# A change to a kernel

A Trainium2 kernel in raw Bass. Each change is traced through the code before it is run; then its result is given, and at the end why.

## The inputs

From the reference program:

~~~python
kernel_name = 'mk_rec_standalone_d1_rec_r8_3a41ec'
~~~

The reference program's inputs, by name, type and shape:

~~~text
r_x: float32 [512, 32, 128]
r_noise: float32 [512, 32, 8]
L0_rec_ln1_w: float32 [128]
L0_rec_ln1_b: float32 [128]
L0_rec_ln2_w: float32 [128]
L0_rec_ln2_b: float32 [128]
L0_rec_Wq: float32 [4, 128, 32]
L0_rec_Wk: float32 [4, 128, 32]
L0_rec_Wv: float32 [4, 128, 32]
L0_rec_Wo: float32 [128, 128]
L0_rec_bo: float32 [128]
L0_rec_Wr: float32 [128, 8]
L0_rec_br: float32 [8]
L0_rec_Wn: float32 [128, 8]
L0_rec_bn: float32 [8]
L0_rec_Wsk: float32 [128, 1]
L0_rec_bsk: float32 [1]
L0_rec_W1: float32 [8, 128, 512]
L0_rec_b1: float32 [8, 512]
L0_rec_W2: float32 [8, 512, 128]
L0_rec_b2: float32 [8, 128]
~~~

## The kernel

This version passes the check below. Parts that the changes do not touch are left out, as marked.

~~~python
from contextlib import ExitStack
import concourse.bass as bass
from concourse import mybir
ALU = mybir.AluOpType
ACT = mybir.ActivationFunctionType
AX = mybir.AxisListType
F32 = mybir.dt.float32
F32R = mybir.dt.float32r
BF16 = mybir.dt.bfloat16
U32 = mybir.dt.uint32
P = 128
EPS = 1e-5
NEG = -1e30
def wait(eng, sem, value):
    if not (isinstance(value, int) and value <= 0):
        eng.wait_ge(sem, value)
def build(nc, x, noise, ln1_w, ln1_b, ln2_w, ln2_b, Wq, Wk, Wv, Wo, bo, Wr, br, Wn, bn, Wsk, bsk,
          W1, b1, W2, b2, out):
    B, T, C = x.shape
    H, _, HS = Wq.shape
    E, _, HF = W1.shape
    K = 2
    N = B * T
    J = 4
    G = J * P
    NG = N // G
    NB = P // T
    CH = HF // P
    MG = K * N // G + E
    ER = N + G
    RW = 132
    LW = 96
    NL = 2 * E + 1
    FAR = 1 << 24
    BLANKS = 5
    SCALE = float(C) ** -0.5
    assert C == P and HS == 32 and T == 32 and H * HS == C and NG % 4 == 0 and MG % 4 == 0
    xt = x.rearrange("b t c -> (b t) c").rearrange("(n p) c -> p n c", p=P)
    noise_t = noise.rearrange("b t e -> (b t) e").rearrange("(n p) e -> p n e", p=P)
    out_t = out.rearrange("b t c -> (b t) c").rearrange("(n p) c -> p n c", p=P)
    rows = nc.dram_tensor("expert_rows", [E * ER + BLANKS * G, RW], F32, kind="Internal").ap()
    results = nc.dram_tensor("expert_results", [K * N, C], F32, kind="Internal").ap()
    results_t = results.rearrange("(k n p) c -> p k n c", k=K, p=P)
    wsplit1 = nc.dram_tensor("split_weights1", [E * P, 2 * HF + CH], F32, kind="Internal").ap()
    wsplit2 = nc.dram_tensor("split_weights2", [E * P, 2 * HF + 1], F32, kind="Internal").ap()
    ctx = ExitStack()
    with ctx:
        def sb(name, shape, dt=F32):
            return ctx.enter_context(nc.sbuf_tensor(name, shape, dt))
        def sem(name):
            return ctx.enter_context(nc.semaphore(name))
        ident = sb("ident", [P, P])
        before = sb("before", [P, P], BF16)
        ones = sb("ones", [P, P], BF16)
        zeros = sb("zeros", [P, P])
        filler = sb("filler", [P, 2 * P], BF16)
        causal = sb("causal", [P, T])
        in_batch = sb("in_batch", [P, NB, T])
# ... lines 59 to 68 left out
        one = sb("one", [P, 1])
        xres = sb("xres", [P, N // P, C])
        noise_sb = sb("noise_sb", [P, N // P, E])
        gates = sb("gates", [P, N // P, K])
        keep = sb("keep", [P, N // P])
        gdiff = sb("gdiff", [P, N // P])
        gexp = sb("gexp", [P, N // P])
        gden = sb("gden", [P, N // P])
        gfirst = sb("gfirst", [P, N // P])
        gsecond = sb("gsecond", [P, N // P])
        fill = sb("fill", [P, E])
        stats = sb("stats", [P, 2, J, 6])
        moments = sb("moments", [P, 2, J, 2])
# ... lines 82 to 88 left out
        z1 = sb("z1", [P, 2, J, C])
        z2 = sb("z2", [P, 2, J, C])
# ... lines 91 to 111 left out
        top = sb("top", [P, J, 8])
# ... lines 113 to 121 left out
        token = sb("token", [P, K, J])
        pay = sb("pay", [P, 2, K, J, RW])
# ... lines 124 to 144 left out
        blank = sb("blank", [P, J, RW])
# ... lines 146 to 155 left out
        hhi = sb("hhi", [P, CH, G], F32R)
        hlo = sb("hlo", [P, CH, G], F32R)
        yT = sb("yT", [C, G])
        yin = [hhi[:, 0:K], hhi[:, K:2 * K], hlo[:, 0:K], hlo[:, K:2 * K]]
        yin = [y.rearrange("p k (j c) -> p k j c", c=C).bitcast(F32) for y in yin]
        half = z1
        fin = z2
        xg = [pay[:, i // 2, i % 2] for i in range(4)]
        yrow = [(z1, z2)[i // 2][:, i % 2] for i in range(4)]
        ps = ctx.enter_context(nc.psum_tensor("ps", [P, 8, 512], F32))
# ... lines 166 to 182 left out
        s_blank_word = sem("blank_word")
        s_blank_out = sem("blank_out")
        s_pay_zeroed = sem("pay_zeroed")
# ... lines 186 to 210 left out
        s_x1_made = sem("x1_made")
# ... lines 212 to 215 left out
        s_route = sem("route")
# ... lines 217 to 224 left out
        s_table = sem("table")
        s_fill_u = sem("fill_u")
        s_gate_exp = sem("gate_exp")
        s_gate = sem("gate")
        s_pads_out = sem("pads_out")
        s_zeros_set = sem("zeros_set")
        s_results_zeroed = sem("results_zeroed")
        s_e_in0 = sem("e_in0")
        s_e_in1 = sem("e_in1")
        s_e_in2 = sem("e_in2")
# ... lines 235 to 243 left out
        s_words_kept = sem("words_kept")
# ... lines 245 to 255 left out
        s_yrow_copied = sem("yrow_copied")
        s_res_out0 = sem("res_out0")
        s_res_out1 = sem("res_out1")
        s_res_out2 = sem("res_out2")
        s_res_out3 = sem("res_out3")
        s_f_in0 = sem("f_in0")
        s_f_in1 = sem("f_in1")
        s_f_in2 = sem("f_in2")
        s_f_in3 = sem("f_in3")
        s_f_half = sem("f_half")
        s_f_made = sem("f_made")
        s_f_out0 = sem("f_out0")
        s_f_out1 = sem("f_out1")
        x_in, sent = [s_x_in0, s_x_in1], [s_sent0, s_sent1]
        w1_in, w2_in = [s_w1_in0, s_w1_in1, s_w1_in2, s_w1_in3], [s_w2_in0, s_w2_in1, s_w2_in2, s_w2_in3]
        e_in = [s_e_in0, s_e_in1, s_e_in2, s_e_in3]
        res_out = [s_res_out0, s_res_out1, s_res_out2, s_res_out3]
        f_in, f_out = [s_f_in0, s_f_in1, s_f_in2, s_f_in3], [s_f_out0, s_f_out1]
        Y_BANKS = (4, 7)
        NORM = 7
        ROUTE = 18
        SENT = 16 * K * J
        CONSTS = 16 * 11
        TABLE = 16
        pay_u = pay[:].bitcast(U32)
        blank_u = blank[:].bitcast(U32)
        def pair(n, par, per):
            if isinstance(n, int):
                return (n // 2) * per
            return n * (per // 2) - par * (per // 2)
        def quad(n, slot, per):
            if isinstance(n, int):
                return (n // 4) * per
            return n * (per // 4) - slot * (per // 4)
        def blocks(eng, body):
            eng.wait_ge(s_table, TABLE)
            used = eng.value_load(blocks_more[0:1, 0:1], min_val=0, max_val=MG - 4) + 4
            for i in range(4):
                body(i, i)
            with eng.Fori(4, MG - 3, 4) as i:
                with eng.If(i < used):
                    for d in range(4):
                        body(i + d, d)
            return used
        def tiles(a, n):
            return a[:, bass.ds(n * J, J), :]
        def tile(a, n, j):
            return a[:, bass.ds(n * J + j, 1), :]
        def pipeline(eng, step):
            for t in range(-2, 5):
                step(t, t % 2)
            with eng.Fori(5, NG - 4, 2) as t:
                step(t, 1)
                step(t + 1, 0)
            for t in range(NG - 3, NG + 3):
                step(t, t % 2)
        def apart(eng, *waits):
            known = [(q, v if isinstance(v, int) else eng.to_reg(v)) for q, v in waits]
            if not all(isinstance(v, int) for _, v in known):
                eng.wait_ge(s_pool_consts, 1)
            for q, v in known:
                wait(eng, q, v)
        def live(n):
            return not isinstance(n, int) or 0 <= n < NG
        def splits(t):
            at = {**{e - 2: e for e in range(4)}, **{NG - 7 + e: e for e in range(4, E)}}
            return at.get(t) if isinstance(t, int) else None
        def has(i):
            return not isinstance(i, int) or i >= 0
        def upto(n):
            return min(n, NG) if isinstance(n, int) else n
        block = ctx.enter_context(nc.Block())
        @block.sync
        def _(sp):
            def load_x(n, par):
                apart(sp, (s_z1, n - 1))
                sp.dma_start(tiles(xres, n), xt[:, bass.ds(n * J, J), :]).then_inc(x_in[par], 16)
            def zero_results(n):
                sp.dma_start(results[bass.ds(n * K * G, K * G), :].rearrange("(p r) c -> p r c", p=P),
                             zeros[:].unsqueeze(1).to_broadcast([P, K * J, C])).then_inc(s_results_zeroed, 16)
            load_x(0, 0)
            load_x(1, 1)
            sp.dma_start(norm1[:, 0:1], ln1_w.unsqueeze(1)).then_inc(s_consts_in, 16)
            sp.dma_start(norm1[:, 1:2], ln1_b.unsqueeze(1)).then_inc(s_consts_in, 16)
            sp.dma_start(norm2[:, 0:1], ln2_w.unsqueeze(1)).then_inc(s_consts_in, 16)
            sp.dma_start(norm2[:, 1:2], ln2_b.unsqueeze(1)).then_inc(s_consts_in, 16)
            sp.dma_start(wq[:], Wq.rearrange("h c s -> c h s")).then_inc(s_consts_in, 16)
            sp.dma_start(wk[:], Wk.rearrange("h c s -> c h s")).then_inc(s_consts_in, 16)
# ... lines 344 to 351 left out
            sp.dma_start(brouter[:, E:2 * E], bn.partition_broadcast(P)).then_inc(s_biases_in, 16)
            sp.dma_start(brouter[:, 2 * E:NL], bsk.partition_broadcast(P)).then_inc(s_biases_in, 16)
            sp.dma_start(noise_sb[:], noise_t).then_inc(s_noise_in, 16)
            sp.wait_ge(s_zeros_set, 1)
            with sp.Fori(2, NG - 1, 2) as n:
                load_x(n, 0)
                zero_results(n)
                load_x(n + 1, 1)
                zero_results(n + 1)
            zero_results(0)
            zero_results(1)
            with nc.allow_non_contiguous_dma(reason="a few KB of biases"):
                for e in range(E):
                    sp.dma_start(bias_t[:, e, 0:CH], b1[e].rearrange("(k p) -> p k", p=P)).then_inc(s_biases_in, 16)
                    sp.dma_start(bias_t[:, e, CH:CH + 1], b2[e].unsqueeze(1)).then_inc(s_biases_in, 16)
            sp.wait_ge(s_biases_in, 16 * (4 + 2 * E))
            with nc.allow_non_contiguous_dma(reason="a few KB of biases"):
                sp.dma_start(wsplit1.rearrange("(e p) w -> p e w", p=P)[:, :, 2 * HF:],
                             bias_t[:, :, 0:CH]).then_inc(s_bias_out, 16)
                sp.dma_start(wsplit2.rearrange("(e p) w -> p e w", p=P)[:, :, 2 * HF:],
                             bias_t[:, :, CH:CH + 1]).then_inc(s_bias_out, 16)
            sp.wait_ge(s_blank_word, 1)
            for e in range(BLANKS):
                sp.dma_start(rows[E * ER + e * G:E * ER + (e + 1) * G, :].rearrange("(p j) c -> p j c", j=J),
                             blank[:]).then_inc(s_blank_out, 16)
            sp.wait_ge(s_fill_u, 1)
            for e in range(E):
                first = sp.value_load(fill_u[0:1, e:e + 1], min_val=0, max_val=E * ER - G)
                sp.dma_start(rows[bass.ds(first, G), :].rearrange("(p j) c -> p j c", j=J),
                             blank[:]).then_inc(s_pads_out, 16)
            sp.wait_ge(s_blank_out, 16 * BLANKS)
            sp.wait_ge(s_pads_out, 16 * E)
# ... lines 384 to 386 left out
            for q in sent:
                sp.wait_ge(q, SENT * NG // 2)
            def load_block(i, slot):
                row = sp.value_load(rows_at[0:1, bass.ds(i, 1)], min_val=0, max_val=E * ER + (BLANKS - 1) * G)
                at = sp.value_load(weights_at[0:1, bass.ds(i, 1)], min_val=0, max_val=(E - 1) * P)
                apart(sp, (s_x32_made, i - 3),
                          (s_words_kept, i - 3))
                sp.dma_start(xg[slot], rows[bass.ds(row, G), :].rearrange("(p j) c -> p j c", j=J)
                             ).then_inc(e_in[slot], 16)
                apart(sp, (s_yT_made, i - 3))
                sp.dma_start(w1x[:, slot].bitcast(F32), wsplit1[bass.ds(at, P), :]).then_inc(w1_in[slot], 16)
                sp.dma_start(w2x[:, slot].bitcast(F32), wsplit2[bass.ds(at, P), :]).then_inc(w2_in[slot], 16)
            load_block(0, 0)
            used = blocks(sp, lambda i, slot: load_block(i + 1, (slot + 1) % 4))
            apart(sp, *[(q, used * (16 * J // 4)) for q in res_out])
            def load_results(n, slot):
                apart(sp, (s_f_made, n - 3))
                for k in range(K):
                    sp.dma_start(yin[slot][:, k], results_t[:, k, bass.ds(n * J, J), :]).then_inc(f_in[slot], 16)
            for n in range(4):
                load_results(n, n)
            with sp.Fori(4, NG - 3, 4) as n:
                for d in range(4):
                    load_results(n + d, d)
        @block.tensor
        def _(pe):
            def transposes(to, of, ready):
                for j in range(J):
                    m = nc.tensor.transpose(to[:, j * P:(j + 1) * P], of[:, j], ident[:])
                m.then_inc(ready, 1)
            def keep_clock(times):
                for _ in range(times):
                    nc.tensor.matmul(ps[:, 0, 2 * P:4 * P], ones[:], filler[:], start=True, stop=True)
# ... lines 420 to 505 left out
            def rows_in(i, slot):
                pe.wait_ge(e_in[slot], quad(i, slot, 16) + 16)
                wait(pe, s_x32_made, i)
                transposes(ps[:, 5, :], xg[slot][:, :, 0:C], s_xgT_made)
            def rows_out(i):
                wait(pe, s_yT_made, i + 1)
                wait(pe, s_yrow_copied, i)
                transposes(ps[:, 6, :], yT[:].rearrange("c (j p) -> c j p", j=J), s_yrow_made)
            def first_layer(i, slot, c):
                par = slot % 2
                w_hi = w1x[:, slot, c * P:(c + 1) * P]
                w_lo = w1x[:, slot, HF + c * P:HF + (c + 1) * P]
                if c == 0:
                    pe.wait_ge(s_x_lo, i + 1)
                    pe.wait_ge(w1_in[slot], quad(i, slot, 16) + 16)
                wait(pe, s_h_hi, (i - 1) * CH + c + 1)
                nc.tensor.matmul(ps[:, c, :], w_hi, xhi[:, par], start=True, stop=False)
                nc.tensor.matmul(ps[:, c, :], w_hi, xlo[:, par], start=False, stop=False)
                nc.tensor.matmul(ps[:, c, :], w_lo, xhi[:, par], start=False, stop=True).then_inc(s_h_made, 1)
            def second_layer(i, slot, c):
                w_hi = w2x[:, slot, c * P:(c + 1) * P]
                w_lo = w2x[:, slot, HF + c * P:HF + (c + 1) * P]
                if c == 0:
                    pe.wait_ge(w2_in[slot], quad(i, slot, 16) + 16)
                    wait(pe, s_yT_made, i - 1)
                pe.wait_ge(s_h_lo, i * CH + c + 1)
                bank = Y_BANKS[slot % 2]
                nc.tensor.matmul(ps[:, bank, :], w_hi, hhi[:, c], start=(c == 0), stop=False)
                nc.tensor.matmul(ps[:, bank, :], w_lo, hhi[:, c], start=False, stop=False)
                nc.tensor.matmul(ps[:, bank, :], w_hi, hlo[:, c], start=False, stop=(c == CH - 1)).then_inc(s_y_part, 1)
            def experts(i, slot):
                for c in range(CH):
                    if has(i - 1):
                        second_layer(i - 1, (slot - 1) % 4, c)
                    first_layer(i, slot, c)
                    if c == 0 and has(i - 2):
                        rows_out(i - 2)
                    if c == 1:
                        rows_in(i + 1, (slot + 1) % 4)
# ... lines 545 to 555 left out
        def _(act):
            raw = wraw[:].rearrange("p (w f) -> p w f", w=2)
            def load_raw(e):
                act.dma_start(wraw[:, 0:HF], W1[e]).then_inc(s_raw_in, 16)
                act.dma_start(wraw[:, HF:2 * HF].rearrange("p (k c) -> p k c", c=C),
                              W2[e].rearrange("(k p) c -> p k c", p=P)).then_inc(s_raw_in, 16)
            def norm_rows(z, which, n):
                for j in range(J):
                    m = nc.scalar.activation(z[:, j:j + 1], tile(xres, n, j), ACT.Identity,
                                             bias=shift[:, which, j:j + 1], scale=rstd[:, which, j:j + 1])
                return m
            def step(t, par):
# ... lines 568 to 634 left out
                if live(n):
                    wait(act, sent[par], pair(n, par, SENT))
                    nc.scalar.activation(pay[:, par, :, :, 0:C], z2[:, par].unsqueeze(1).to_broadcast([P, K, J, C]),
                                         ACT.Copy).then_inc(s_pay_made, 1)
# ... lines 639 to 645 left out
            act.wait_ge(s_consts_in, CONSTS)
            act.wait_ge(s_pool_consts, 1)
            pipeline(nc.scalar, step)
            act.wait_ge(s_route, NG * ROUTE)
            nc.scalar.activation(gexp[:], gdiff[:], ACT.Exp).then_inc(s_gate_exp, 1)
            def affine_rows(i):
                act.wait_ge(s_xgT_made, i + 1)
                wait(act, s_x_lo, i)
                nc.scalar.activation(x32[:], ps[:, 5, :], ACT.Identity, bias=norm2[:, 1:2],
                                     scale=norm2[:, 0:1]).then_inc(s_x32_made, 1)
            def experts(i, slot):
                for c in range(CH):
                    act.wait_ge(s_h_made, i * CH + c + 1)
                    wait(act, s_h_lo, i * CH + c - 1)
                    b1_c = w1x[:, slot, 2 * HF + c:2 * HF + c + 1].bitcast(F32)
                    nc.scalar.activation(h32[:, c % 2], ps[:, c, :], ACT.Relu, bias=b1_c).then_inc(s_h32_made, 1)
                    wait(act, s_y_part, (i - 1) * CH + c + 1)
                    nc.scalar.activation(hhi[:, c], ps[:, c, :], ACT.Relu, bias=b1_c).then_inc(s_h_hi, 1)
                    if c == 1:
                        affine_rows(i + 1)
            affine_rows(0)
            blocks(nc.scalar, experts)
            def store(n, par):
                act.wait_ge(s_f_made, n + 1)
                act.dma_start(out_t[:, bass.ds(n * J, J), :], fin[:, par]).then_inc(f_out[par], 16)
            with nc.scalar.Fori(0, NG - 1, 2) as n:
                store(n, 0)
                store(n + 1, 1)
            for q in f_out:
                act.wait_ge(q, 16 * NG // 2)
        @block.vector
        def _(dve):
            ev = nc.vector
            def step(t, par):
# ... lines 680 to 684 left out
                if live(n):
                    dve.wait_ge(s_wo_made, n + 1)
                    dve.wait_ge(s_bo_added, n + 1)
                    ev.tensor_tensor(tiles(xres, n), ps[:, 4, :].rearrange("p (j c) -> p j c", j=J), tiles(xres, n),
                                     ALU.add).then_inc(s_x1_made, 1)
                if norms:
                    if live(t + 2):
# ... lines 692 to 745 left out
                if live(n):
                    zn = logit[:, :, E:2 * E]
                    dve.wait_ge(s_noise_log, n + 1)
                    if isinstance(n, int) and n == 0:
                        dve.wait_ge(s_noise_in, 16)
                    ev.scalar_tensor_tensor(spl[:], zn, 0.0, nlog[:], ALU.max, ALU.add).then_inc(s_route, 1)
                    dve.wait_ge(s_route, n * ROUTE + 4)
                    ev.tensor_tensor(nsp[:], spl[:], tiles(noise_sb, n), ALU.mult).then_inc(s_route, 1)
                    dve.wait_ge(s_route, n * ROUTE + 5)
                    ev.tensor_tensor(noisy[:], nsp[:], logit[:, :, 0:E], ALU.add).then_inc(s_route, 1)
                    apart(dve, (s_route, n * ROUTE + 6))
                    for j in range(J):
# ... lines 758 to 760 left out
                    for j in range(J):
                        m = ev.max_index(top_i[:, j], top[:, j], noisy[:, j])
                    m.then_inc(s_route, 1)
                    ev.tensor_tensor(gdiff[:, bass.ds(n * J, J)], top[:, :, 1], top[:, :, 0],
                                     ALU.subtract).then_inc(s_route, 1)
                    dve.wait_ge(s_route, n * ROUTE + 8)
                    ev.scalar_tensor_tensor(top_f[:], top_i[:, :, 0:K].rearrange("p j k -> p k j"), 1.0,
                                            keep[:, bass.ds(n * J, J)].unsqueeze(1).to_broadcast([P, K, J]),
                                            ALU.add, ALU.mult).then_inc(s_route, 1)
                    dve.wait_ge(s_route, n * ROUTE + 10)
                    ev.tensor_tensor(hot[:].rearrange("p k j e -> p (k j) e"),
                                     top_f[:].rearrange("p k j -> p (k j)").unsqueeze(2).to_broadcast([P, K * J, E]),
                                     expert_no[:].unsqueeze(1).to_broadcast([P, K * J, E]),
                                     ALU.is_equal).then_inc(s_route, 1)
                    dve.wait_ge(s_route, n * ROUTE + 11)
                    wait(dve, s_rank_made, n)
                    ev.tensor_tensor(hot_any[:], hot[:, 0], hot[:, 1], ALU.add).then_inc(s_route, 1)
                    ev.tensor_scalar(far[:], keep[:, bass.ds(n * J, J)], -float(FAR), float(FAR), ALU.mult,
                                     ALU.add).then_inc(s_route, 1)
                n = t
                if live(n):
# ... lines 782 to 787 left out
                if live(n):
# ... lines 789 to 800 left out
                    ev.tensor_tensor(rows_of[:, odd].rearrange("p (k j) -> p k j", k=K),
                                     row_sum[:].rearrange("p (k j) -> p k j", k=K),
                                     far[:].unsqueeze(1).to_broadcast([P, K, J]), ALU.add).then_inc(s_route, 1)
                n = t
                if live(n):
# ... lines 806 to 810 left out
                if e is not None:
                    dve.wait_ge(s_cut_high, e + 1)
                    ev.tensor_tensor(wcut[:, :, HF:2 * HF], wraw[:].rearrange("p (w f) -> p w f", w=2),
                                     wcut[:, :, 0:HF].bitcast(F32), ALU.subtract).then_inc(s_cut_low, 1)
            dve.wait_ge(s_pool_consts, 1)
            ev.tensor_reduce(causal[:], in_batch[:].rearrange("p b u -> p u b"), AX.X, ALU.add).then_inc(s_causal_made, 1)
            dve.wait_ge(s_causal_made, 1)
            dve.wait_ge(s_biases_in, 16 * 4)
            pipeline(nc.vector, step)
            dve.wait_ge(s_route, NG * ROUTE)
            ev.tensor_copy(fill_u[:], fill[:]).then_inc(s_fill_u, 1)
            ev.tensor_tensor(count[:], fill[:], region_no[:], ALU.subtract).then_inc(s_table, 1)
            dve.wait_ge(s_table, 1)
            ev.tensor_tensor(over[:], count[:].unsqueeze(2).to_broadcast([P, E, NG]),
                             steps512[:].unsqueeze(1).to_broadcast([P, E, NG]), ALU.is_gt).then_inc(s_table, 1)
            dve.wait_ge(s_table, 2)
            ev.tensor_reduce(blocks_of[:], over[:], AX.X, ALU.add).then_inc(s_table, 1)
            dve.wait_ge(s_table, 3)
            ev.tensor_tensor(ends3[:], below[:], blocks_of[:].unsqueeze(1).to_broadcast([P, E, E]),
                             ALU.mult).then_inc(s_table, 1)
            dve.wait_ge(s_table, 4)
            ev.tensor_reduce(ends[:], ends3[:], AX.X, ALU.add).then_inc(s_table, 1)
            ev.tensor_scalar(jump[:], blocks_of[:], float(-G), float(ER), ALU.mult, ALU.add).then_inc(s_table, 1)
            dve.wait_ge(s_table, 6)
# ... lines 835 to 840 left out
            dve.wait_ge(s_table, 9)
            ev.tensor_reduce(row_part[:], past_jump[:], AX.X, ALU.add).then_inc(s_table, 1)
            ev.tensor_scalar(weights_at[:], exp_f[:], float(E - 1), float(P), ALU.min, ALU.mult).then_inc(s_table, 1)
            dve.wait_ge(s_table, 11)
            ev.scalar_tensor_tensor(rows_at[:], block_no[:], float(G), row_part[:], ALU.mult,
                                    ALU.add).then_inc(s_table, 1)
            ev.tensor_tensor(fours_used[:], fours[:], ends[:, E - 1:E].to_broadcast([P, MG // 4]),
                             ALU.is_lt).then_inc(s_table, 1)
            dve.wait_ge(s_table, 13)
            ev.tensor_reduce(fours_sum[:], fours_used[:], AX.X, ALU.add).then_inc(s_table, 1)
            dve.wait_ge(s_table, 14)
            ev.tensor_scalar(fours_sum[:], fours_sum[:], 1.0, 4.0, ALU.max, ALU.mult).then_inc(s_table, 1)
            dve.wait_ge(s_table, 15)
            ev.tensor_scalar(blocks_more[:], fours_sum[:], -4.0, None, ALU.add).then_inc(s_table, 1)
            dve.wait_ge(s_gate_exp, 1)
            ev.tensor_scalar(gden[:], gexp[:], 1.0, None, ALU.add).then_inc(s_gate, 1)
            dve.wait_ge(s_gate, 1)
            ev.reciprocal(gfirst[:], gden[:]).then_inc(s_gate, 1)
            dve.wait_ge(s_gate, 2)
            ev.tensor_tensor(gates[:, :, 0], gfirst[:], keep[:], ALU.mult).then_inc(s_gate, 1)
            ev.tensor_tensor(gsecond[:], gexp[:], gfirst[:], ALU.mult).then_inc(s_gate, 1)
            dve.wait_ge(s_gate, 4)
            ev.tensor_tensor(gates[:, :, 1], gsecond[:], keep[:], ALU.mult).then_inc(s_gate, 1)
            dve.wait_ge(s_gate, 5)
            def split_rows(i, par):
                dve.wait_ge(s_x32_made, i + 1)
                wait(dve, s_h_made, (i - 1) * CH)
                ev.tensor_copy(xhi[:, par], x32[:]).then_inc(s_x_hi, 1)
                dve.wait_ge(s_x_hi, i + 1)
                ev.tensor_tensor(xlo[:, par], x32[:], xhi[:, par].bitcast(F32), ALU.subtract).then_inc(s_x_lo, 1)
            def copy_yT(i, slot):
                dve.wait_ge(s_y_part, (i + 1) * CH)
                wait(dve, s_yrow_made, i)
                ev.tensor_scalar(yT[:], ps[:, Y_BANKS[slot % 2], :], w2x[:, slot, 2 * HF:2 * HF + 1].bitcast(F32), None,
                                 ALU.add).then_inc(s_yT_made, 1)
            def copy_rows(i, slot):
                dve.wait_ge(s_yrow_made, i + 1)
                wait(dve, res_out[slot], quad(i, slot, 16 * J))
                ev.tensor_copy(yrow[slot].rearrange("p j c -> p (j c)"), ps[:, 6, :]).then_inc(s_yrow_copied, 1)
            def keep_words(i, slot):
                dve.wait_ge(e_in[slot], quad(i, slot, 16) + 16)
                wait(dve, res_out[slot], quad(i, slot, 16 * J))
                ev.tensor_copy(words[:, slot], xg[slot][:, :, C].bitcast(U32)).then_inc(s_words_kept, 1)
            def experts(i, slot):
                par = slot % 2
                for c in range(CH):
                    if c == 3 and has(i - 1):
                        copy_yT(i - 1, (slot - 1) % 4)
                    dve.wait_ge(s_h_hi, i * CH + c + 1)
                    wait(dve, s_y_part, (i - 1) * CH + c + 1)
                    ev.tensor_tensor(hlo[:, c], h32[:, c % 2], hhi[:, c].bitcast(F32), ALU.subtract).then_inc(s_h_lo, 1)
                    if c == 0 and has(i - 2):
                        copy_rows(i - 2, (slot - 2) % 4)
                    if c == 1:
                        split_rows(i + 1, 1 - par)
                keep_words(i + 1, (slot + 1) % 4)
            split_rows(0, 0)
            keep_words(0, 0)
            used = blocks(nc.vector, experts)
            copy_rows(used - 2, 2)
            copy_yT(used - 1, 3)
            copy_rows(used - 1, 3)
            def combine(n, slot):
                par = slot % 2
                dve.wait_ge(f_in[slot], quad(n, slot, 16 * K) + 16 * K)
                for j in range(J):
                    m = ev.scalar_tensor_tensor(half[:, par, j:j + 1], yin[slot][:, 0, j:j + 1],
                                                tile(gates, n, j)[:, 0, 0:1], tile(xres, n, j), ALU.mult, ALU.add)
                m.then_inc(s_f_half, 1)
                dve.wait_ge(s_f_half, n + 1)
                wait(dve, f_out[par], pair(n, par, 16))
                for j in range(J):
                    m = ev.scalar_tensor_tensor(fin[:, par, j:j + 1], yin[slot][:, 1, j:j + 1],
                                                tile(gates, n, j)[:, 0, 1:2], half[:, par, j:j + 1], ALU.mult, ALU.add)
                m.then_inc(s_f_made, 1)
            for n in range(4):
                combine(n, n)
            with nc.vector.Fori(4, NG - 3, 4) as n:
                for d in range(4):
                    combine(n + d, d)
        @block.gpsimd
        def _(pool):
            g = nc.gpsimd
# ... lines 924 to 928 left out
            g.memset(ones[:], 1.0)
            g.memset(one[:], 1.0)
            g.memset(filler[:], 1.0)
            g.memset(zeros[:], 0.0).then_inc(s_zeros_set, 1)
            g.iota(expert_no[:], [[1, E]], base=1, channel_multiplier=0, allow_small_or_imprecise_dtypes=True)
            g.iota(fill[:], [[ER, E]], base=0, channel_multiplier=0, allow_small_or_imprecise_dtypes=True)
            g.iota(region_no[:], [[ER, E]], base=0, channel_multiplier=0, allow_small_or_imprecise_dtypes=True)
            g.iota(steps512[:], [[G, NG]], base=0, channel_multiplier=0, allow_small_or_imprecise_dtypes=True)
            g.iota(fours[:], [[4, MG // 4]], base=0, channel_multiplier=0, allow_small_or_imprecise_dtypes=True)
            g.iota(block_no[:], [[1, MG + 1]], base=0, channel_multiplier=0, allow_small_or_imprecise_dtypes=True)
            pool.wait_ge(s_ident_set, 1)
            g.affine_select(ident[:], ident[:], pattern=[[-1, P]], compare_op=ALU.not_equal, fill=1.0, base=0,
                            channel_multiplier=1)
            pool.wait_ge(s_mask_set, 3)
            g.affine_select(in_batch[:], in_batch[:], pattern=[[-T, NB], [-1, T]], compare_op=ALU.is_ge, fill=NEG,
                            base=0, channel_multiplier=1).then_inc(s_batch_mask, 1)
            pool.wait_ge(s_batch_mask, 1)
            g.affine_select(in_batch[:], in_batch[:], pattern=[[-T, NB], [0, T]], compare_op=ALU.is_ge, fill=0.0,
                            base=0, channel_multiplier=1)
            g.affine_select(before[:], before[:], pattern=[[1, P]], compare_op=ALU.is_gt, fill=0.0, base=0,
                            channel_multiplier=-1)
            g.affine_select(below[:], below[:], pattern=[[1, E], [-1, E]], compare_op=ALU.is_ge, fill=0.0, base=0,
                            channel_multiplier=0).then_inc(s_pool_consts, 1)
            g.iota(token[:], [[N, K], [P, J]], base=0, channel_multiplier=1,
                   allow_small_or_imprecise_dtypes=True).then_inc(s_token_next, 1)
            g.memset(pay[:], 0.0).then_inc(s_pay_zeroed, 1)
            g.memset(blank[:], 0.0).then_inc(s_blank_set, 1)
            pool.wait_ge(s_blank_set, 1)
            g.iota(blank_u[:, :, C:C + 1], [[0, J]], base=FAR, channel_multiplier=0).then_inc(s_blank_word, 1)
            def step(t, par):
                odd = 1 - par
                n = t + 2
                if live(n):
                    apart(pool, (s_z1, n + 1))
                    g.tensor_tensor(tiles(xres, n), tiles(xres, n), bo_row[:].unsqueeze(1).to_broadcast([P, J, C]),
                                    ALU.add).then_inc(s_bo_added, 1)
                n = t
                if live(n):
                    apart(pool, (s_p_inv, n + 1),
                                (s_pT_made, n))
                    g.tensor_tensor(pn[:], probs[:], prec[:].unsqueeze(3).to_broadcast([P, H, J, T]),
                                    ALU.mult).then_inc(s_p_norm, 1)
                n = t - 3
                if live(n):
                    apart(pool, (sent[odd], pair(n, odd, SENT)),
                                (s_token_next, n + 1))
                    g.tensor_copy(pay_u[:, odd, :, :, C], token[:]).then_inc(s_word_made, 1)
                    apart(pool, (s_word_made, n + 1))
                    g.tensor_scalar(token[:], token[:], float(G), None, ALU.add).then_inc(s_token_next, 1)
                    apart(pool, (s_route, n * ROUTE + 18),
                                (s_pay_made, n + 1))
                    for k in range(K):
                        for j in range(J):
                            g.indirect_dma_start(rows, bass.IndirectOffsetOnAxis(
                                ap=rows_of[:, odd, k * J + j:k * J + j + 1], axis=0),
                                pay[:, odd, k, j, :], None, bounds_check=E * ER - 1,
                                oob_is_err=False).then_inc(sent[odd], 16)
            pool.wait_ge(s_pay_zeroed, 1)
            pool.wait_ge(s_biases_in, 16 * 4)
            pipeline(nc.gpsimd, step)
            def scatter(i, slot):
                apart(pool, (s_yrow_copied, i + 1))
                for j in range(J):
                    g.indirect_dma_start(results, bass.IndirectOffsetOnAxis(
                        ap=words[:, slot, j:j + 1], axis=0),
                        yrow[slot][:, j, :], None, bounds_check=K * N - 1,
                        oob_is_err=False).then_inc(res_out[slot], 16)
            def experts(i, slot):
                if has(i - 2):
                    scatter(i - 2, (slot - 2) % 4)
            pool.wait_ge(s_results_zeroed, 16 * NG)
            used = blocks(nc.gpsimd, experts)
            scatter(used - 2, 2)
            scatter(used - 1, 3)
_INS = ['r_x', 'r_noise', 'L0_rec_ln1_w', 'L0_rec_ln1_b', 'L0_rec_ln2_w', 'L0_rec_ln2_b', 'L0_rec_Wq', 'L0_rec_Wk',
        'L0_rec_Wv', 'L0_rec_Wo', 'L0_rec_bo', 'L0_rec_Wr', 'L0_rec_br', 'L0_rec_Wn', 'L0_rec_bn', 'L0_rec_Wsk',
        'L0_rec_bsk', 'L0_rec_W1', 'L0_rec_b1', 'L0_rec_W2', 'L0_rec_b2']
def kernel(**inputs):
# ... lines 1007 to 1012 left out
    for name in _INS:
        a = _np.ascontiguousarray(inputs[name])
        arrays[f"in_{name}"] = a
        args.append(nc.dram_tensor(f"in_{name}", a.shape, _mybir.dt.from_np(a.dtype), kind="ExternalInput").ap())
    out = nc.dram_tensor("out_0", inputs['r_x'].shape, _mybir.dt.float32, kind="ExternalOutput").ap()
    build(nc, *args, out)
    r = _run(nc, [arrays], core_ids=[0])
    return r.results[0]["out_0"]
~~~

## The check

Each version is built for the chip and then run in the instruction-level simulator with its race detector on. The run must end, and the outputs must be finite and agree with the reference within bounds. A version can fail by a data race, a semaphore race, a deadlock, NaN or inf, wrong values, a read of memory that it has not written, or a refusal by the build. The simulator fills memory that was never written with NaN and refuses most reads of bytes that still belong to an earlier tile.

## Change 1, to the kernel above

~~~diff
--- before.py
+++ after.py
@@ -33,14 +33,13 @@
     NL = 2 * E + 1
     FAR = 1 << 24
     BLANKS = 5
+    BEHIND = 4
     SCALE = float(C) ** -0.5
     assert C == P and HS == 32 and T == 32 and H * HS == C and NG % 4 == 0 and MG % 4 == 0
     xt = x.rearrange("b t c -> (b t) c").rearrange("(n p) c -> p n c", p=P)
     noise_t = noise.rearrange("b t e -> (b t) e").rearrange("(n p) e -> p n e", p=P)
-    out_t = out.rearrange("b t c -> (b t) c").rearrange("(n p) c -> p n c", p=P)
+    out_t = out[0:N, :].rearrange("(n p) c -> p n c", p=P)
     rows = nc.dram_tensor("expert_rows", [E * ER + BLANKS * G, RW], F32, kind="Internal").ap()
-    results = nc.dram_tensor("expert_results", [K * N, C], F32, kind="Internal").ap()
-    results_t = results.rearrange("(k n p) c -> p k n c", k=K, p=P)
     wsplit1 = nc.dram_tensor("split_weights1", [E * P, 2 * HF + CH], F32, kind="Internal").ap()
     wsplit2 = nc.dram_tensor("split_weights2", [E * P, 2 * HF + 1], F32, kind="Internal").ap()
     ctx = ExitStack()
@@ -52,7 +51,6 @@
         ident = sb("ident", [P, P])
         before = sb("before", [P, P], BF16)
         ones = sb("ones", [P, P], BF16)
-        zeros = sb("zeros", [P, P])
         filler = sb("filler", [P, 2 * P], BF16)
         causal = sb("causal", [P, T])
         in_batch = sb("in_batch", [P, NB, T])
@@ -69,13 +67,7 @@
         one = sb("one", [P, 1])
         xres = sb("xres", [P, N // P, C])
         noise_sb = sb("noise_sb", [P, N // P, E])
-        gates = sb("gates", [P, N // P, K])
         keep = sb("keep", [P, N // P])
-        gdiff = sb("gdiff", [P, N // P])
-        gexp = sb("gexp", [P, N // P])
-        gden = sb("gden", [P, N // P])
-        gfirst = sb("gfirst", [P, N // P])
-        gsecond = sb("gsecond", [P, N // P])
         fill = sb("fill", [P, E])
         stats = sb("stats", [P, 2, J, 6])
         moments = sb("moments", [P, 2, J, 2])
@@ -156,10 +148,10 @@
         hhi = sb("hhi", [P, CH, G], F32R)
         hlo = sb("hlo", [P, CH, G], F32R)
         yT = sb("yT", [C, G])
-        yin = [hhi[:, 0:K], hhi[:, K:2 * K], hlo[:, 0:K], hlo[:, K:2 * K]]
-        yin = [y.rearrange("p k (j c) -> p k j c", c=C).bitcast(F32) for y in yin]
-        half = z1
-        fin = z2
+        gate_e = sb("gate_e", [P, 4, J, 2])
+        gate_d = sb("gate_d", [P, J])
+        gate_r = sb("gate_r", [P, J])
+        gate = sb("gate", [P, 4, J])
         xg = [pay[:, i // 2, i % 2] for i in range(4)]
         yrow = [(z1, z2)[i // 2][:, i % 2] for i in range(4)]
         ps = ctx.enter_context(nc.psum_tensor("ps", [P, 8, 512], F32))
@@ -225,10 +217,11 @@
         s_table = sem("table")
         s_fill_u = sem("fill_u")
         s_gate_exp = sem("gate_exp")
+        s_gate_den = sem("gate_den")
+        s_gate_inv = sem("gate_inv")
         s_gate = sem("gate")
         s_pads_out = sem("pads_out")
-        s_zeros_set = sem("zeros_set")
-        s_results_zeroed = sem("results_zeroed")
+        s_x1_out = sem("x1_out")
         s_e_in0 = sem("e_in0")
         s_e_in1 = sem("e_in1")
         s_e_in2 = sem("e_in2")
@@ -258,19 +251,10 @@
         s_res_out1 = sem("res_out1")
         s_res_out2 = sem("res_out2")
         s_res_out3 = sem("res_out3")
-        s_f_in0 = sem("f_in0")
-        s_f_in1 = sem("f_in1")
-        s_f_in2 = sem("f_in2")
-        s_f_in3 = sem("f_in3")
-        s_f_half = sem("f_half")
-        s_f_made = sem("f_made")
-        s_f_out0 = sem("f_out0")
-        s_f_out1 = sem("f_out1")
         x_in, sent = [s_x_in0, s_x_in1], [s_sent0, s_sent1]
         w1_in, w2_in = [s_w1_in0, s_w1_in1, s_w1_in2, s_w1_in3], [s_w2_in0, s_w2_in1, s_w2_in2, s_w2_in3]
         e_in = [s_e_in0, s_e_in1, s_e_in2, s_e_in3]
         res_out = [s_res_out0, s_res_out1, s_res_out2, s_res_out3]
-        f_in, f_out = [s_f_in0, s_f_in1, s_f_in2, s_f_in3], [s_f_out0, s_f_out1]
         Y_BANKS = (4, 7)
         NORM = 7
         ROUTE = 18
@@ -330,9 +314,9 @@
             def load_x(n, par):
                 apart(sp, (s_z1, n - 1))
                 sp.dma_start(tiles(xres, n), xt[:, bass.ds(n * J, J), :]).then_inc(x_in[par], 16)
-            def zero_results(n):
-                sp.dma_start(results[bass.ds(n * K * G, K * G), :].rearrange("(p r) c -> p r c", p=P),
-                             zeros[:].unsqueeze(1).to_broadcast([P, K * J, C])).then_inc(s_results_zeroed, 16)
+            def store_x1(n):
+                sp.wait_ge(s_x1_made, n + 1)
+                sp.dma_start(out_t[:, bass.ds(n * J, J), :], tiles(xres, n)).then_inc(s_x1_out, 16)
             load_x(0, 0)
             load_x(1, 1)
             sp.dma_start(norm1[:, 0:1], ln1_w.unsqueeze(1)).then_inc(s_consts_in, 16)
@@ -352,14 +336,13 @@
             sp.dma_start(brouter[:, E:2 * E], bn.partition_broadcast(P)).then_inc(s_biases_in, 16)
             sp.dma_start(brouter[:, 2 * E:NL], bsk.partition_broadcast(P)).then_inc(s_biases_in, 16)
             sp.dma_start(noise_sb[:], noise_t).then_inc(s_noise_in, 16)
-            sp.wait_ge(s_zeros_set, 1)
-            with sp.Fori(2, NG - 1, 2) as n:
+            for n in range(2, BEHIND + 2):
+                load_x(n, n % 2)
+            with sp.Fori(BEHIND + 2, NG - 1, 2) as n:
                 load_x(n, 0)
-                zero_results(n)
+                store_x1(n - BEHIND - 2)
                 load_x(n + 1, 1)
-                zero_results(n + 1)
-            zero_results(0)
-            zero_results(1)
+                store_x1(n - BEHIND - 1)
             with nc.allow_non_contiguous_dma(reason="a few KB of biases"):
                 for e in range(E):
                     sp.dma_start(bias_t[:, e, 0:CH], b1[e].rearrange("(k p) -> p k", p=P)).then_inc(s_biases_in, 16)
@@ -374,6 +357,10 @@
             for e in range(BLANKS):
                 sp.dma_start(rows[E * ER + e * G:E * ER + (e + 1) * G, :].rearrange("(p j) c -> p j c", j=J),
                              blank[:]).then_inc(s_blank_out, 16)
+            sp.dma_start(out[N:N + G, :].rearrange("(p j) c -> p j c", j=J),
+                         blank[:, :, 0:C]).then_inc(s_x1_out, 16)
+            for n in range(NG - BEHIND - 2, NG):
+                store_x1(n)
             sp.wait_ge(s_fill_u, 1)
             for e in range(E):
                 first = sp.value_load(fill_u[0:1, e:e + 1], min_val=0, max_val=E * ER - G)
@@ -399,15 +386,6 @@
             load_block(0, 0)
             used = blocks(sp, lambda i, slot: load_block(i + 1, (slot + 1) % 4))
             apart(sp, *[(q, used * (16 * J // 4)) for q in res_out])
-            def load_results(n, slot):
-                apart(sp, (s_f_made, n - 3))
-                for k in range(K):
-                    sp.dma_start(yin[slot][:, k], results_t[:, k, bass.ds(n * J, J), :]).then_inc(f_in[slot], 16)
-            for n in range(4):
-                load_results(n, n)
-            with sp.Fori(4, NG - 3, 4) as n:
-                for d in range(4):
-                    load_results(n + d, d)
         @block.tensor
         def _(pe):
             def transposes(to, of, ready):
@@ -646,8 +624,10 @@
             act.wait_ge(s_consts_in, CONSTS)
             act.wait_ge(s_pool_consts, 1)
             pipeline(nc.scalar, step)
-            act.wait_ge(s_route, NG * ROUTE)
-            nc.scalar.activation(gexp[:], gdiff[:], ACT.Exp).then_inc(s_gate_exp, 1)
+            def gate_rows(i, slot):
+                act.wait_ge(e_in[slot], quad(i, slot, 16) + 16)
+                wait(act, s_gate, i - 3)
+                nc.scalar.activation(gate_e[:, slot], xg[slot][:, :, C + 1:C + 3], ACT.Exp).then_inc(s_gate_exp, 1)
             def affine_rows(i):
                 act.wait_ge(s_xgT_made, i + 1)
                 wait(act, s_x_lo, i)
@@ -663,16 +643,11 @@
                     nc.scalar.activation(hhi[:, c], ps[:, c, :], ACT.Relu, bias=b1_c).then_inc(s_h_hi, 1)
                     if c == 1:
                         affine_rows(i + 1)
+                    if c == 2:
+                        gate_rows(i + 1, (slot + 1) % 4)
             affine_rows(0)
+            gate_rows(0, 0)
             blocks(nc.scalar, experts)
-            def store(n, par):
-                act.wait_ge(s_f_made, n + 1)
-                act.dma_start(out_t[:, bass.ds(n * J, J), :], fin[:, par]).then_inc(f_out[par], 16)
-            with nc.scalar.Fori(0, NG - 1, 2) as n:
-                store(n, 0)
-                store(n + 1, 1)
-            for q in f_out:
-                act.wait_ge(q, 16 * NG // 2)
         @block.vector
         def _(dve):
             ev = nc.vector
@@ -761,8 +736,11 @@
                     for j in range(J):
                         m = ev.max_index(top_i[:, j], top[:, j], noisy[:, j])
                     m.then_inc(s_route, 1)
-                    ev.tensor_tensor(gdiff[:, bass.ds(n * J, J)], top[:, :, 1], top[:, :, 0],
-                                     ALU.subtract).then_inc(s_route, 1)
+                    wait(dve, sent[odd], pair(n, odd, SENT))
+                    second = top[:, :, 1].unsqueeze(1).to_broadcast([P, K, J])
+                    first = top[:, :, 0].unsqueeze(1).to_broadcast([P, K, J])
+                    ev.tensor_tensor(pay[:, odd, 1, :, C + 2], top[:, :, 1], top[:, :, 0], ALU.subtract)
+                    ev.tensor_tensor(pay[:, odd, :, :, C + 1], second, first, ALU.subtract).then_inc(s_route, 1)
                     dve.wait_ge(s_route, n * ROUTE + 8)
                     ev.scalar_tensor_tensor(top_f[:], top_i[:, :, 0:K].rearrange("p j k -> p k j"), 1.0,
                                             keep[:, bass.ds(n * J, J)].unsqueeze(1).to_broadcast([P, K, J]),
@@ -815,6 +793,7 @@
             dve.wait_ge(s_pool_consts, 1)
             ev.tensor_reduce(causal[:], in_batch[:].rearrange("p b u -> p u b"), AX.X, ALU.add).then_inc(s_causal_made, 1)
             dve.wait_ge(s_causal_made, 1)
+            dve.wait_ge(s_pay_zeroed, 1)
             dve.wait_ge(s_biases_in, 16 * 4)
             pipeline(nc.vector, step)
             dve.wait_ge(s_route, NG * ROUTE)
@@ -852,16 +831,6 @@
             ev.tensor_scalar(fours_sum[:], fours_sum[:], 1.0, 4.0, ALU.max, ALU.mult).then_inc(s_table, 1)
             dve.wait_ge(s_table, 15)
             ev.tensor_scalar(blocks_more[:], fours_sum[:], -4.0, None, ALU.add).then_inc(s_table, 1)
-            dve.wait_ge(s_gate_exp, 1)
-            ev.tensor_scalar(gden[:], gexp[:], 1.0, None, ALU.add).then_inc(s_gate, 1)
-            dve.wait_ge(s_gate, 1)
-            ev.reciprocal(gfirst[:], gden[:]).then_inc(s_gate, 1)
-            dve.wait_ge(s_gate, 2)
-            ev.tensor_tensor(gates[:, :, 0], gfirst[:], keep[:], ALU.mult).then_inc(s_gate, 1)
-            ev.tensor_tensor(gsecond[:], gexp[:], gfirst[:], ALU.mult).then_inc(s_gate, 1)
-            dve.wait_ge(s_gate, 4)
-            ev.tensor_tensor(gates[:, :, 1], gsecond[:], keep[:], ALU.mult).then_inc(s_gate, 1)
-            dve.wait_ge(s_gate, 5)
             def split_rows(i, par):
                 dve.wait_ge(s_x32_made, i + 1)
                 wait(dve, s_h_made, (i - 1) * CH)
@@ -876,11 +845,21 @@
             def copy_rows(i, slot):
                 dve.wait_ge(s_yrow_made, i + 1)
                 wait(dve, res_out[slot], quad(i, slot, 16 * J))
-                ev.tensor_copy(yrow[slot].rearrange("p j c -> p (j c)"), ps[:, 6, :]).then_inc(s_yrow_copied, 1)
+                dve.wait_ge(s_gate, i + 1)
+                ev.tensor_tensor(yrow[slot], ps[:, 6, :].rearrange("p (j c) -> p j c", c=C),
+                                 gate[:, slot].unsqueeze(2).to_broadcast([P, J, C]),
+                                 ALU.mult).then_inc(s_yrow_copied, 1)
             def keep_words(i, slot):
                 dve.wait_ge(e_in[slot], quad(i, slot, 16) + 16)
                 wait(dve, res_out[slot], quad(i, slot, 16 * J))
                 ev.tensor_copy(words[:, slot], xg[slot][:, :, C].bitcast(U32)).then_inc(s_words_kept, 1)
+            def make_gates(i, slot):
+                dve.wait_ge(s_gate_exp, i + 1)
+                ev.tensor_scalar(gate_d[:], gate_e[:, slot, :, 0], 1.0, None, ALU.add).then_inc(s_gate_den, 1)
+                dve.wait_ge(s_gate_den, i + 1)
+                ev.reciprocal(gate_r[:], gate_d[:]).then_inc(s_gate_inv, 1)
+                dve.wait_ge(s_gate_inv, i + 1)
+                ev.tensor_tensor(gate[:, slot], gate_r[:], gate_e[:, slot, :, 1], ALU.mult).then_inc(s_gate, 1)
             def experts(i, slot):
                 par = slot % 2
                 for c in range(CH):
@@ -894,30 +873,14 @@
                     if c == 1:
                         split_rows(i + 1, 1 - par)
                 keep_words(i + 1, (slot + 1) % 4)
+                make_gates(i + 1, (slot + 1) % 4)
             split_rows(0, 0)
             keep_words(0, 0)
+            make_gates(0, 0)
             used = blocks(nc.vector, experts)
             copy_rows(used - 2, 2)
             copy_yT(used - 1, 3)
             copy_rows(used - 1, 3)
-            def combine(n, slot):
-                par = slot % 2
-                dve.wait_ge(f_in[slot], quad(n, slot, 16 * K) + 16 * K)
-                for j in range(J):
-                    m = ev.scalar_tensor_tensor(half[:, par, j:j + 1], yin[slot][:, 0, j:j + 1],
-                                                tile(gates, n, j)[:, 0, 0:1], tile(xres, n, j), ALU.mult, ALU.add)
-                m.then_inc(s_f_half, 1)
-                dve.wait_ge(s_f_half, n + 1)
-                wait(dve, f_out[par], pair(n, par, 16))
-                for j in range(J):
-                    m = ev.scalar_tensor_tensor(fin[:, par, j:j + 1], yin[slot][:, 1, j:j + 1],
-                                                tile(gates, n, j)[:, 0, 1:2], half[:, par, j:j + 1], ALU.mult, ALU.add)
-                m.then_inc(s_f_made, 1)
-            for n in range(4):
-                combine(n, n)
-            with nc.vector.Fori(4, NG - 3, 4) as n:
-                for d in range(4):
-                    combine(n + d, d)
         @block.gpsimd
         def _(pool):
             g = nc.gpsimd
@@ -929,7 +892,6 @@
             g.memset(ones[:], 1.0)
             g.memset(one[:], 1.0)
             g.memset(filler[:], 1.0)
-            g.memset(zeros[:], 0.0).then_inc(s_zeros_set, 1)
             g.iota(expert_no[:], [[1, E]], base=1, channel_multiplier=0, allow_small_or_imprecise_dtypes=True)
             g.iota(fill[:], [[ER, E]], base=0, channel_multiplier=0, allow_small_or_imprecise_dtypes=True)
             g.iota(region_no[:], [[ER, E]], base=0, channel_multiplier=0, allow_small_or_imprecise_dtypes=True)
@@ -949,12 +911,12 @@
                             channel_multiplier=-1)
             g.affine_select(below[:], below[:], pattern=[[1, E], [-1, E]], compare_op=ALU.is_ge, fill=0.0, base=0,
                             channel_multiplier=0).then_inc(s_pool_consts, 1)
-            g.iota(token[:], [[N, K], [P, J]], base=0, channel_multiplier=1,
+            g.iota(token[:], [[0, K], [P, J]], base=0, channel_multiplier=1,
                    allow_small_or_imprecise_dtypes=True).then_inc(s_token_next, 1)
             g.memset(pay[:], 0.0).then_inc(s_pay_zeroed, 1)
             g.memset(blank[:], 0.0).then_inc(s_blank_set, 1)
             pool.wait_ge(s_blank_set, 1)
-            g.iota(blank_u[:, :, C:C + 1], [[0, J]], base=FAR, channel_multiplier=0).then_inc(s_blank_word, 1)
+            g.iota(blank_u[:, :, C:C + 1], [[1, J]], base=N, channel_multiplier=J).then_inc(s_blank_word, 1)
             def step(t, par):
                 odd = 1 - par
                 n = t + 2
@@ -988,15 +950,17 @@
             pipeline(nc.gpsimd, step)
             def scatter(i, slot):
                 apart(pool, (s_yrow_copied, i + 1))
+                if has(i - 1):
+                    apart(pool, (res_out[(slot - 1) % 4], quad(i - 1, (slot - 1) % 4, 16 * J) + 16 * J))
                 for j in range(J):
-                    g.indirect_dma_start(results, bass.IndirectOffsetOnAxis(
+                    g.indirect_dma_start(out, bass.IndirectOffsetOnAxis(
                         ap=words[:, slot, j:j + 1], axis=0),
-                        yrow[slot][:, j, :], None, bounds_check=K * N - 1,
-                        oob_is_err=False).then_inc(res_out[slot], 16)
+                        yrow[slot][:, j, :], None, bounds_check=N + G - 1,
+                        compute_op=ALU.add).then_inc(res_out[slot], 16)
             def experts(i, slot):
                 if has(i - 2):
                     scatter(i - 2, (slot - 2) % 4)
-            pool.wait_ge(s_results_zeroed, 16 * NG)
+            pool.wait_ge(s_x1_out, 16 * (NG + 1))
             used = blocks(nc.gpsimd, experts)
             scatter(used - 2, 2)
             scatter(used - 1, 3)
@@ -1014,7 +978,9 @@
         a = _np.ascontiguousarray(inputs[name])
         arrays[f"in_{name}"] = a
         args.append(nc.dram_tensor(f"in_{name}", a.shape, _mybir.dt.from_np(a.dtype), kind="ExternalInput").ap())
-    out = nc.dram_tensor("out_0", inputs['r_x'].shape, _mybir.dt.float32, kind="ExternalOutput").ap()
+    shape = inputs['r_x'].shape
+    rows = shape[0] * shape[1]
+    out = nc.dram_tensor("out_0", (rows + 512, shape[2]), _mybir.dt.float32, kind="ExternalOutput").ap()
     build(nc, *args, out)
     r = _run(nc, [arrays], core_ids=[0])
-    return r.results[0]["out_0"]
+    return r.results[0]["out_0"][:rows].reshape(shape)
~~~

### Trace

1. The diff, in order.
- `BEHIND = 4`; `out_t` now views `out[0:N, :]`; DRAM `results`, `results_t` go.
- SBUF `zeros`, `gates`, `gdiff`, `gexp`, `gden`, `gfirst`, `gsecond`, `yin`, `half`, `fin` go; `gate_e`, `gate_d`, `gate_r`, `gate` (a few hundred bytes per partition) come.
- Semaphores: `s_gate_den`, `s_gate_inv`, `s_x1_out` added; zero, `f_in`, `f_half`, `f_made`, `f_out` ones removed.
- SP: `store_x1` replaces `zero_results`; a blank store to `out[N:N+G]`; `load_results` removed.
- ACT: `gate_rows` reads `xg[slot]` columns C+1 and C+2; final stores removed.
- DVE: logit differences go into `pay`; a wait on `s_pay_zeroed`; `make_gates` added; `copy_rows` multiplies; `combine` removed.
- GpSimd: token pattern, blank word, and an accumulating scatter to `out`, serialised per block.
- Host: `out_0` has `rows + 512` rows.

2. Gate algebra. With d = top1 − top0, `pay[:, odd, :, :, C + 1]` holds d for both k, and column C+2 holds d for k=1 and the memset 0 for k=0. The gate is exp(C+2)/(1+exp(C+1)): 1/(1+e^d) for k=0 and e^d/(1+e^d) for k=1, equal to the old gates. `keep` leaves the product, but dropped tokens get `far` = 2^24 added to their row, so `bounds_check=E * ER - 1` drops them and x1 remains.

3. Route counts and slot. Is ROUTE = 18 disturbed? Two subtracts carry one increment, as one did. The waits run +8, +10, +11 unchanged, and the scatter's +18 comes after both on VectorE, a strict FIFO according to the Trainium skill. Is `odd` the right slot? `rows_of[:, odd]` shares the 18 counts of one n, and GpSimd scatters `pay[:, odd]` with `n = t - 3`; the assignment of n in DVE's `step` is left out. The slot reuse is guarded by `wait(dve, sent[odd], pair(n, odd, SENT))`: for n=2 it needs 128, all of tile 0. The first write follows `s_pay_zeroed`.

4. x1 stores. Counts: the loop starts at 6 and stores tiles 0 to NG−7; the tail stores NG−6 to NG−1; the pad store makes NG+1. GpSimd waits `16 * (NG + 1)`, so all are landed before any accumulation. Can SP block the loads it must issue? Store of tile 0 follows load 6; x1 of a tile precedes its routing at t−3, so at most step 3 is needed, with norms touching tile 5. Loads to 6 are already issued, so no cycle shows. After `s_x1_made` the printed code writes no more to that tile of `xres`.

5. Scratch rows. `base=N`, pattern `[[1, J]]`, multiplier J give N+4p+j, so N to N+511, inside the N+512 rows of `out`. Tokens are p + 128j + 512n, matching the tile layout. Pads in one block are distinct consecutive words, so no index repeats within one scatter.

6. Accumulation order. Two experts add to the same token row, and the Trainium skill says an accumulate must wait for an earlier DMA's semaphore on the same bytes. `scatter(i)` waits `quad(i - 1, ..., 64) + 64` on the previous slot: scatter(1) needs 64 on slot 0, scatter(5) needs 128 on slot 0. Each block is complete before the next. The four DMAs of one block name different rows. SP's last wait, `used * 16` per slot, still covers all scatters. Accumulate from GpSimd is the allowed engine.

7. Gate buffers. `gate_rows(i)` waits `s_gate >= i-3`, so block i−4 has consumed `gate_e`. `copy_rows(i)` waits `s_gate >= i+1`. For `gate[slot]`, `make_gates(m)` follows `copy_rows(m-3)`, whose `s_yrow_made` wait passes through PE's `wait(pe, s_yrow_copied, i)`, so `copy_rows(m-4)` has finished. `tensor_tensor` in `copy_rows` takes one PSUM and one SBUF input, which is legal.

8. The new reader of `xg`. Is a slot reloaded only after `gate_rows` has read it? `load_block(i)` overwrites block i−4 after
`apart(sp, (s_x32_made, i - 3), (s_words_kept, i - 3))`.
Neither semaphore counts `gate_rows`. On ACT, `gate_rows(i-4)` comes after `affine_rows(i-4)`, which raises `s_x32_made`; on DVE, `keep_words(i-4)` comes before `make_gates(i-4)`, the only wait on `s_gate_exp`. So these two waits give no order.

9. Is there an indirect order? SP has passed `load_block(i-1)`, which waits `s_yT_made >= i-4`, that is `copy_yT(i-5)`. On DVE that sits in `experts(i-4)` at c=3, after `make_gates(i-4)`, which waited for `gate_rows(i-4)`. So a middle trip such as i=8 is closed: load 7 waits `s_yT_made >= 4`, `copy_yT(3)` follows `make_gates(4)`, and block 4 has been read.

10. First reuse, i=4. `body(3, 3)` calls `load_block(4, 0)`. Loads 1, 2 and 3 have yT values −2, −1 and 0, and `wait` skips every value at or below 0. Load 4 therefore waits only `s_x32_made >= 1` and `s_words_kept >= 1`, then issues the DMA to `xg[0]`; its own `s_yT_made >= 1` wait stands after that DMA.
ACT issues `affine_rows(0)`, then `gate_rows(0, 0)`, which reads `xg[0][:, :, C + 1:C + 3]`. The increment to `s_x32_made` is from the earlier activation. `keep_words(0)` depends on `e_in[0]` and on DVE's previous work, not on `s_gate_exp`. Nothing puts `gate_rows(0)` before the write of load 4, whose 132 columns include 129 and 130.

11. Could timing hide it? The activation is short and the DMA takes about 2 µs, so the values may well be right, yet a detector following semaphores sees an unordered read and write. Load 5 is closed: load 4 waits `s_yT_made >= 1`, after `make_gates(1)`. Only slot 0's first reload is open, and `blocks` always runs it.

12. Weighing. Arithmetic, counts, scratch rows and accumulation order all close. The one open pair is `gate_rows(0)` reading `xg[0]` against `load_block(4)` writing it, present on every run as an unordered access. The forecast is a data race there.

Verdict before the run: it fails with a data race (chance of passing: 24 in 100).

### Result

The version failed with a data race.

~~~text
RaceCondition: Single-core race (core 0)
WRITE(pay) without proper synchronization with prior op READ(pay) which is Activation instruction #690, but this WRITE is only synchronized with Activation instructions through #689. The current op is SDMA packets on HWDGE queue of SP (qSPDynamicHW) engines 0,1,2,3,4,5,6,7,8,9,10,11,12,13,14,15 (#124 on engine 0).
Prior Instruction I-3781 : ACT Activation wait:S[e_in0]>=16 out=[dt.float32@gate_e_set:[[32, 128], [1, 8]]] in=[dt.float32@pay_set+129:[[2112, 128], [132, 4], [1, 2]], 0, 1, 0] func=ActivationFunctionType.Exp  update:S[gate_exp]++1
Current Instruction I-478 :  SP DMACopy out=[dt.float32@pay_set:[[2112, 128], [1, 528]], R64[SP_bcreg0_lo:SP_bcreg0_hi]] in=[dt.float32@expert_rows_set:R[SP_tmp_476][[528, 128], [1, 528]], R64[SP_bcreg0_lo:SP_bcreg0_hi]] queue=qSPDynamicHW mode=Copy oob_is_err=True cce_op=AluOpType.bypass single_packet=False ant_dge_precooked=True  update:S[e_in0]+=16
~~~

## Trying a fix

Step 10 found this fault. The message's prior read is `gate_rows(0)` on ACT (#690, `pay_set+129`, the four-slot `xg[0]`), and the SP write adding 16 to `e_in0` is load 4. Its `s_x32_made` wait covers ACT only through #689; a count of `s_gate_exp` is missing.

~~~diff
--- before.py
+++ after.py
@@ -378,5 +378,6 @@
                 at = sp.value_load(weights_at[0:1, bass.ds(i, 1)], min_val=0, max_val=(E - 1) * P)
                 apart(sp, (s_x32_made, i - 3),
-                          (s_words_kept, i - 3))
+                          (s_words_kept, i - 3),
+                          (s_gate_exp, i - 3))
                 sp.dma_start(xg[slot], rows[bass.ds(row, G), :].rearrange("(p j) c -> p j c", j=J)
                              ).then_inc(e_in[slot], 16)
~~~

Load i now waits for i-3 raises of `s_gate_exp`, so block i-4 has been read before its slot is overwritten; load 4 waits for 1. `gate_rows(i - 4)` needs only loads and gates already issued or made, so no cycle arises. The wait also orders the next raise of `e_in` after ACT's wait. The remaining risk is a fault hidden later, in the accumulating scatters or the values, since the run stopped at the first reload. Chance of passing: 85 in 100.

The patched version failed with a semaphore race.

~~~text
SemaphoreRace: The program ends on core 0 but no engine of the core is ordered after these semaphore increments. Wait for each on core 0 before the program ends (a plain Pool drain also waits for Pool's own DMAs):
  semaphore $171 w1_in0: SP (I-686) (incremented it to 144)
  semaphore $175 w2_in0: SP (I-691) (incremented it to 144)
~~~

### A second try, on top of the first

The first fault is gone: the run now reaches the program's end, where a second fault shows that the first one hid. `blocks` loads one block ahead, so its last body calls `load_block(used, 0)`. The count 144 on `w1_in0` and `w2_in0` is nine loads of 16, the ninth being block 32, so `used` is 32. PE waits in `first_layer` and `second_layer` only up to block 31, that is for 128. The `e_in` count of that load is covered, since `rows_in`, `gate_rows` and `keep_words` run for i + 1. Before the change `load_results` followed on SP's queue and DVE waited for `f_in`, which likely ordered these increments; the change removed both. The end needs waits for `quad(used, 0, 16) + 16`, that is 32 * 4 + 16 = 144. SP already holds `used` and waits there for `res_out`. The look-ahead is always in slot 0, because `used` is a multiple of 4.

~~~diff
--- before.py
+++ after.py
@@ -388,4 +388,6 @@
             used = blocks(sp, lambda i, slot: load_block(i + 1, (slot + 1) % 4))
             apart(sp, *[(q, used * (16 * J // 4)) for q in res_out])
+            for q in (w1_in[0], w2_in[0]):
+                sp.wait_ge(q, quad(used, 0, 16) + 16)
         @block.tensor
         def _(pe):
~~~

Both waits name exactly the counts in the message, and SP has issued both loads before it waits, so they end. All other block loads are waited for by PE, and the scatters by SP's `res_out` waits. The new risk is small: two more computed wait values on SP. What remains is the comparison of values, which may come only after this end check; the gate algebra and the serialised accumulation held in steps 2 and 6. Chance of passing: 87 in 100.

The patched version passed the check.

The run confirms both hunks together in the simulator with its race detector, with values within bounds; it was not run on a chip. The patch cures the faults. From load 5 on, the `s_gate_exp` wait adds no new order. At load 4 it gives up overlap of `gate_rows(0)` with the copy. The first cause's "four-slot `xg[0]`" is wrong: it is one slot of four, with four rows. Its forecast's "needs only loads and gates" leaves out ACT's earlier waits, such as `s_xgT_made` and `s_h_made`. PE's work on the last block rests on left-out lines.

## Why change 1 failed

A refill must be ordered, directly or indirectly, after the completion of every compute instruction that reads its slot. That follows from the code and the first message. Before the change the readers of `xg` were the transposes and `keep_words`, which `s_x32_made` and `s_words_kept` cover. The Trainium skill's architecture overview calls unsynchronised access to the same memory a real hazard between independent engines, so a chip could read block 4's logit differences in place of block 0's.

The second rule concerns the end: some engine must be ordered after each increment by a DMA before the program ends, also after those of a load made one block ahead that nothing consumes. The second message states it. Before the change the later `load_results` copies and DVE's `f_in` waits likely gave that order.

The trace in hindsight. Step 10 decided it; step 9 correctly shows i=8 closed, and step 11 closes load 5. The counts 128 in step 3, NG+1 in step 4, and 64 and 128 in step 6 recount correctly. Step 3's slot and step 4's freedom from a cycle rest partly on the left-out body of `step`. The patched version's pass, which keeps the accumulating scatter, scratch rows, x1 stores and gate algebra, settles those doubts for the simulator. Step 12's "The one open pair" missed the end of the program: step 1 lists `load_results` and `f_in` as removed, and step 6 checks SP's last wait for the scatters alone, so the final look-ahead weight loads were not traced.

To carry over. When a change adds a reader to a rotating load buffer, check that the refill is ordered after that reader's completion, by a wait on its own increment or on one that can only follow it, and test the first reuse by hand, where waits with values of zero or less are skipped and an indirect order may not yet exist. When it removes the last phase of a program, check which earlier increments that phase's waits had ordered before the end.
